# A change to a kernel

A Trainium2 kernel in raw Bass. Each change is traced through the code before it is run; then its result is given, and at the end why.

## The inputs

From the reference program:

~~~python
kernel_name = 'mk_seq_postln_d2_jaxref_r8_7fea7b'
~~~

The reference program's inputs, by name, type and shape:

~~~text
L0_attn_x: float32 [8, 256, 256]
L0_attn_in_proj_w: float32 [768, 256]
L0_attn_in_proj_b: float32 [768]
L0_attn_short_w: float32 [768, 1, 3]
L0_attn_short_b: float32 [768]
L0_attn_mlp_w0: float32 [64, 3]
L0_attn_mlp_b0: float32 [64]
L0_attn_sin_freq: float32 [1, 64]
L0_attn_mlp_w1: float32 [64, 64]
L0_attn_mlp_b1: float32 [64]
L0_attn_mlp_w2: float32 [64, 64]
L0_attn_mlp_b2: float32 [64]
L0_attn_mlp_w3: float32 [256, 64]
L0_attn_filter_bias: float32 [256]
L0_attn_out_proj_w: float32 [256, 256]
L0_attn_out_proj_b: float32 [256]
L0_ffn_W1: float32 [1024, 256]
L0_ffn_W2: float32 [256, 1024]
L0_ffn_W3: float32 [1024, 256]
L1_attn_Wq: float32 [256, 256]
L1_attn_Wk: float32 [256, 64]
L1_attn_Wv: float32 [256, 64]
L1_attn_Wo: float32 [256, 256]
L1_ffn_w_gate: float32 [256, 64]
L1_ffn_w_shared_up: float32 [256, 128]
L1_ffn_w_shared_down: float32 [64, 256]
L1_ffn_w_up: float32 [64, 256, 64]
L1_ffn_w_down: float32 [64, 32, 256]
~~~

## The kernel

This version passes the check below. Parts that the changes do not touch are left out, as marked.

~~~python
from contextlib import ExitStack
import concourse.bass as bass
from concourse import mybir
F32 = mybir.dt.float32
F32R = mybir.dt.float32r
BF16 = mybir.dt.bfloat16
U32 = mybir.dt.uint32
I32 = mybir.dt.int32
ALU = mybir.AluOpType
ACT = mybir.ActivationFunctionType
AX_X = mybir.AxisListType.X
P = 128
NB, L, D = 8, 256, 256
TOK = NB * L
LT = L // P
# ... lines 16 to 23 left out
E, EH, HS = 64, 32, 64
TOPK, CAP = 6, 128
EPT = P // EH
ET = E // EPT
# ... lines 28 to 33 left out
ROUND = 12582912.0
MLP_COLS = (64, 128, 192, 448, 452, 708, 964)
EW = 3 * D + P
NSLOT = E * CAP
CODE, GATE, DEST = D, D + 8, D + 14
RW = D + 20
NOWHERE = 1 << 20
# ... lines 41 to 46 stand in the diff
                 out):
    with ExitStack() as ctx:
        layers_memory = ExitStack()
        def sb(name, shape, dt=F32):
            return layers_memory.enter_context(nc.sbuf_tensor(name, shape, dt))
        def lent(name, shape, dt=F32):
            with nc.sbuf_tensor(name, shape, dt) as buffer:
# ... lines 54 to 58 left out
        xtok = keep_sb("xtok", [P, NB * LT, D])
# ... lines 60 to 63 left out
        scratch = keep_sb("scratch", [P, 1])
# ... lines 65 to 73 left out
        before = keep_sb("before", [P, E], BF16)
# ... lines 75 to 81 left out
        dests_both = keep_sb("dests", [P, 2, LT, TOPK])
# ... lines 83 to 125 left out
        slot_int, own_int, dest_int = x3s[:, 0, 0:E].bitcast(I32), x3s[:, 0, E:2 * E].bitcast(I32), \
            x3s[:, 1, 0:LT * TOPK].bitcast(I32)
# ... lines 128 to 162 left out
        def d_sb(name, shape, dt=F32):
            return keep_sb("mix_" + name, shape, dt)
        wex = d_sb("wex", [P, ET + 1, 3 * D])
        hshared = d_sb("hshared", [HS, TOK])
        gshared = d_sb("gshared", [HS, RTOK])
        vshared = d_sb("vshared", [HS, RTOK])
        gx = d_sb("gx", [P, XBUF, EPT, RW])
        gxT = d_sb("gxT", [P, 2, 2, 2 * D])
        gth = d_sb("gth", [P, 2, CAP])
        gh = d_sb("gh", [P, 2, CAP])
        gy = d_sb("gy", [P, YBUF, EPT, D])
        mine = d_sb("mine", [P, ET, EPT, TOPK])
        both = d_sb("both", [P, ET, EPT, 2, TOPK])
        gate_dest = d_sb("gate_dest", [P, ET, EPT, 2])
        where = d_sb("where", [P, ET, EPT], U32)
# ... lines 178 to 183 stand in the diff
        ps = ctx.enter_context(nc.psum_tensor("ps", [P, 8, 512], F32))
        bank = [ps[:, n, :] for n in range(8)]
        s_mat, s_filt, s_conv, s_u, s_wout, s_x, s_xT, s_w2l, s_wc = (sem("s_" + n) for n in (
            "mat", "filt", "conv", "u", "wout", "x", "xT", "w2l", "wc"))
        s_wb = [sem("s_w1"), sem("s_w3")]
        s_zero, s_sent, s_wex = sem("s_zero"), sem("s_sent"), sem("s_wex")
# ... lines 190 to 192 left out
        s_back = [sem(f"s_back{n}") for n in range(KBUF)]
        s_out = [sem(f"s_out{n}") for n in range(2)]
# ... lines 195 to 201 left out
        i_ids = sem("i_ids")
        i_pads = sem("i_pads")
        i_bout = sem("i_bout")
        names = """a_full a_free a_u a_conv a_vT a_vtok a_Vr a_Yr a_Yi a_yx a_ln a_x1hi a_x1T a_dve a_pool a_var
                   a_rstd a_kept a_Vi b_full b_free b_th b_g b_h b_ln b_x2T b_dve b_pool b_var b_rstd
                   b_kept c_qv c_sq c_ms c_rs c_q c_v c_qt c_qtc c_ktc c_s c_p c_pv c_y c_den c_ssum c_yn c_wo c_ss
# ... lines 208 to 214 stand in the diff
                self.eng, self.s, self.per, self.n = eng, s, per, 0
            def begin(self, b):
                if self.n and self.per is None:
                    self.per = self.n
                self.b, self.n = b, 0
            def link(self, ins):
# ... lines 221 to 224 left out
        def at(eng, name, b, k, per):
            eng.wait_ge(S[name], b * per + k)
        def ago(eng, name, b, k, per):
            if not (isinstance(b, int) and b == 0):
                eng.wait_ge(S[name], (b - 1) * per + k)
        def hold():
            nc.vector.memset(scratch[:, :], 0.0)
        def tiles(b):
            return bass.ds(b * LT, LT)
        def toks(b):
            return bass.ds(b * L, L)
        def halves(t):
            return t.rearrange("p (a n) -> p a n", a=2)
        ORDER = """R.ln1 R.ln2 A.u0 B.up0 C.qv A.u1 R.tr B.up1 A.u2 R.logit B.up2 B.up3 C.q A.vT B.up4
                   B.up5 A.real C.qt A.imag S.send B.up6 C.s0 B.up7 C.s1 A.mix C.p0 C.s2 R.route B.down0 B.down1
                   A.back C.p1 A.out C.s3 C.p2 C.p3 A.ln1 A.ln2 B.down2 C.den B.down3 B.ln1 C.spread
                   B.ln2 A.tr R.pos R.slot C.out0 C.out1 C.square B.tr""".split()
        FIRST = """F.0 A.u0 F.1 F.2 A.u1 F.3 A.u2 A.vT F.4 A.real F.5 F.6 A.imag A.mix A.back A.out A.ln1
                   A.ln2 A.tr F.7""".split()
        LAST_BUT_ONE = """R.ln1 B.up0 C.qv B.up1 B.up2 B.up3 R.ln2 S.send R.tr R.logit C.q B.up4 C.qt B.up5
                          B.up6 C.s0 C.s1 C.p0 C.s2 R.route B.up7 B.down0 B.down1 C.p1 C.s3 C.p2 C.p3
                          C.den B.down2 B.down3 C.spread B.ln1 R.pos R.slot C.out0 C.out1 B.ln2 C.square
                          B.tr""".split()
        LAST = """R.ln1 C.qv R.ln2 R.tr R.logit R.route R.pos C.q S.send H.0 C.qt C.s0 C.s1 C.p0 C.s2 H.1 C.p1 R.slot
                  T.send C.s3 C.p2 C.p3 C.den C.spread H.2 C.out0 C.out1 C.square""".split()
        LAST_ROUTING = "R.ln1 R.ln2 R.tr R.logit R.route R.pos R.slot T.send H.3".split()
        def layers(eng, steps, after_first=None):
# ... lines 252 to 262 left out
            with eng.Fori(4, NB) as i:
                turn(i, i - 1, i - 2, i - 3, i - 4)
            turn(None, NB - 1, NB - 2, NB - 3, NB - 4, LAST_BUT_ONE)
            turn(None, None, NB - 1, NB - 2, NB - 3, LAST)
            turn(None, None, None, NB - 1, None, LAST_ROUTING)
        def sent_before(eng, b):
            if not (isinstance(b, int) and b == 0):
                eng.wait_ge(s_sent, b * 16 * LT * TOPK)
        def first_two_through(eng):
            at(eng, "a_kept", NB - 1, 1, 1)
            at(eng, "b_kept", NB - 1, 1, 1)
            at(eng, "b_x2T", NB - 1, 1, 1)
# ... lines 275 to 278 left out
        def _(sp):
            sp.dma_start(mlp_sb, mlp).then_inc(s_filt, 16)
            sp.dma_start(decay_sb[:, :, :], decay).then_inc(s_filt, 16)
            sp.dma_start(ident_sb[:, :], ident_in).then_inc(s_mat, 16)
            sp.dma_start(mats_sb[:, :, :], mats).then_inc(s_mat, 16)
            sp.dma_start(w2_sb[:, :, :], w2).then_inc(s_w2l, 16)
            sp.dma_start(bout[:, :], b_out).then_inc(s_x, 16)
            sp.dma_start(xtok[:, :, :], x).then_inc(s_x, 16)
            for q, src in enumerate((w1, w3)):
                sp.dma_start(w13raw[:, q, :, :], src).then_inc(s_wb[q], 16)
            for dst, src in ((wqv_sb[:, :, :], wqv), (wg_sb[:, :, :], wgate)):
                sp.dma_start(dst, src).then_inc(s_wc, 16)
            heads = wo.rearrange("(m a s) g d -> a s m g d", m=2, a=2)
            for g in range(2):
                for i in range(4):
                    n = (4 * g + i) * DH
                    sp.dma_start(wo_sb[n:n + DH, :, :], heads[i // 2, 0:DH, :, i % 2 * 2 + g, :]).then_inc(s_wc, 16)
            sp.wait_ge(i_zero, 1)
            zero = send[:, LT - 1, :]
            sp.dma_start(xdisp.rearrange("(p r) w -> p r w", p=P),
                         zero.unsqueeze(1).broadcast_to([P, NSLOT // P, RW])).then_inc(s_zero, 16)
            sp.dma_start(routed.rearrange("(p r) w -> p r w", p=P),
                         zero[:, 0:D].unsqueeze(1).broadcast_to([P, TOK * TOPK // P, D])).then_inc(s_zero, 16)
            first_two_through(sp)
            sp.dma_start(wex[:, ET, :], wexp[ET, :, 0:3 * D]).then_inc(s_wexs, 16)
            sp.dma_start(wex[:, 0:ET, :], wexp[0:ET, :, 0:3 * D].rearrange("j p w -> p j w")).then_inc(s_wex, 16)
            sp.wait_ge(s_sent, NB * 16 * LT * TOPK)
            for j in range(GROUPS):
                if j >= XBUF:
                    sp.wait_ge(s_gy[(j - XBUF) % YBUF], 16 * EPT * ((j - XBUF) // YBUF + 1))
                rows = xdisp[j * EPT * CAP:(j + 1) * EPT * CAP, :].rearrange("(e p) w -> p e w", p=P)
                sp.dma_start(gx[:, j % XBUF, :, :], rows).then_inc(s_gx[j % XBUF], 16)
            for n in range(YBUF):
# ... lines 312 to 319 stand in the diff
                sp.wait_ge(s_out[n], 16 * (NB // 2))
        @block.scalar
        def _(act):
            act.dma_start(conv_sb[:, :], conv).then_inc(s_conv, 16)
            act.dma_start(xT0[:, :, 0:L], xT[:, :, 0:L]).then_inc(s_u, 16)
            act.dma_start(win[:, :, :], w_in).then_inc(s_u, 16)
            act.dma_start(wout[:, :, :], w_out).then_inc(s_wout, 16)
# ... lines 327 to 334 left out
            def a_u(b, part):
                at(act, "a_full", b, part + 1, 9)
                ago(act, "a_yx" if part == 2 else "a_vT", b, 1, 1)
                for q in range(2):
                    m = 4 - 2 * part + q
                    nc.scalar.activation(u[:, m, 2:L + 2], halves(bank[0])[:, q, :], ACT.Identity,
                                         bias=bin_sb[:, m:m + 1])
                    last = nc.scalar.activation(uc[:, m, :], halves(bank[0])[:, q, :], ACT.Identity,
                                                bias=bias2[:, m:m + 1], scale=sw[:, 2, m:m + 1])
                last.then_inc(S["a_u"], 1)
            def a_vtok(b):
                at(act, "a_full", b, 4, 9)
                nc.scalar.activation(vtok[:, :, :], halves(bank[0]), ACT.Copy).then_inc(S["a_vtok"], 1)
            def a_spec(b, k):
                at(act, "a_full", b, 5 + k, 9)
                ago(act, "a_Yr", b, 1, 1)
                ago(act, "a_Yi", b, 1, 1)
                nc.scalar.activation((Vr, Vi)[k][:, :, :], halves(bank[0]), ACT.Copy)\
                    .then_inc(S[("a_Vr", "a_Vi")[k]], 1)
            def a_x1T(b):
                at(act, "a_full", b, 9, 9)
                ago(act, "b_full", b, 8, 10)
                nc.scalar.activation(x1hi[:, :, :], halves(bank[0]), ACT.Copy).then_inc(S["a_x1hi"], 1)
            def b_th(b, h):
# ... lines 359 to 361 left out
                else:
                    ago(act, "b_g", b, h + 7, 8)
                nc.scalar.activation(th[:, h % 2, :], bank[1 + h % 2][:, 0:L], ACT.Tanh, scale=0.5)\
                    .then_inc(S["b_th"], 1)
            def b_x2T(b):
                at(act, "b_full", b, 10, 10)
                ago(act, "c_qv", b, 1, 1)
                nc.scalar.activation(x2T[:, :, :], halves(bank[2]), ACT.Copy).then_inc(S["b_x2T"], 1)
# ... lines 370 to 398 left out
            def c_ss(b):
                at(act, "c_wo", b, 1, 1)
                at(act, "c_ms", b, 1, 1)
                for t in range(LT):
                    last = nc.scalar.activation(sq[:, t, 0:D], halves(bank[5])[:, t, :], ACT.Square,
                                                scale=D ** -0.5)
                last.then_inc(S["c_ss"], 1)
            def c_ynT(b):
                at(act, "c_back", b, 1, 1)
                nc.scalar.activation(ynT[:, :, :], halves(bank[6]), ACT.Copy).then_inc(S["c_ynT"], 1)
            def c_x3(b):
                at(act, "c_tr", b, 1, 1)
                nc.scalar.activation(x3s[:, :, :], halves(bank[5]), ACT.Copy).then_inc(S["c_x3"], 1)
# ... lines 412 to 418 left out
            def c_sc(b):
                at(act, "c_lg", b, 1, 1)
                ago(act, "c_pick", b, 1, 1)
                nc.scalar.activation(rep[:, :, :], bank[5][:, 0:LT * E].rearrange("p (t e) -> p t e", t=LT),
                                     ACT.Tanh, scale=0.5).then_inc(S["c_sc"], 1)
            def h_act(r):
# ... lines 425 to 427 left out
                ago(act, "h_h", r, 1, 1)
                nc.scalar.activation(gshared[:, :], bank[r % 2][0:HS, :], ACT.Tanh, scale=0.5).then_inc(S["h_th"], 1)
                nc.scalar.activation(vshared[:, :], bank[r % 2][HS:2 * HS, :], ACT.Copy).then_inc(S["h_v"], 1)
# ... lines 431 to 445 left out
            def g_tanh(j):
# ... lines 447 to 449 left out
                nc.scalar.activation(gth[:, j % 2, :], bank[j % 2][:, 0:CAP], ACT.Tanh, scale=0.5)\
                    .then_inc(S["g_th"], 1)
            def g_rows(j):
# ... lines 453 to 456 left out
                for i in (0, 1):
                    last = nc.scalar.activation(gy[:, j % YBUF, i, :], bank[4 + i][:, 0:D], ACT.Copy,
                                                scale=gate_dest[:, j, i, 0:1])
                last.then_inc(S["g_ya"], 1)
            g_half(0)
            for j in range(GROUPS):
                if j + 1 < GROUPS:
                    g_half(j + 1)
                g_tanh(j)
                if j:
# ... lines 467 to 472 stand in the diff
        def _(pe):
            mm, tr = nc.tensor.matmul, nc.tensor.transpose
            ident = ident_sb[:, :]
            def f_pe(k):
                if k == 0:
                    pe.wait_ge(s_filt, 32)
                    mm(bank[3][0:FO, 0:L], m0, pos_sb, start=True, stop=True).then_inc(i_pe, 1)
                elif k < 3:
                    pe.wait_ge(i_act, k)
                    mm(bank[3][0:FO, 0:L], (m1, m2)[k - 1], hf, start=True, stop=True).then_inc(i_pe, 1)
                elif k == 3:
                    pe.wait_ge(i_act, 3)
                    for t in range(LT):
                        last = mm(halves(bank[3])[:, t, :], hf[:, t * P:(t + 1) * P], m3, start=True, stop=True)
                    last.then_inc(i_pe, 1)
                else:
                    pe.wait_ge(i_dve, 20)
                    pe.wait_ge(s_mat, 32)
                    for q, (first, wide) in enumerate((("cos_t", "cos_w"), ("msin_t", "msin_w"))):
                        view = halves(bank[1 + q])
                        mm(view[:, 0, :], mat[first], taps[:, 0, :], start=True, stop=True)
                        mm(view[:, 1, :], mat[first], taps[:, 1, :], start=True, stop=False)
                        last = mm(view[:, 1, :], mat[wide], taps[:, 0, :], start=False, stop=True)
                    last.then_inc(i_pe, 1)
            def hadamard():
                pe.wait_ge(i_w2, 6)
                for q in range(HT // 2):
                    mm(bank[4 + q][:, :], mat["had"], w2_tmp[:, 2 * q:2 * q + 2, :].rearrange("p a d -> p (a d)"),
# ... lines 501 to 504 left out
            def a_u(b, part):
# ... lines 506 to 508 left out
                for q in range(2):
                    m = 4 - 2 * part + q
                    for c in range(DT):
                        last = mm(halves(bank[0])[:, q, :], win[:, c, m * P:(m + 1) * P], xT0[:, c, toks(b)],
                                  start=c == 0, stop=c == DT - 1)
                last.then_inc(S["a_full"], 1)
            def a_wait(b, k):
                name, n, per = (("a_x1T", 1, 1), ("a_u", 1, 3), ("a_u", 2, 3), ("a_u", 3, 3), ("a_vtok", 1, 1),
                                ("a_Vr", 1, 1), ("a_Vi", 1, 1), ("a_yx", 1, 1), ("a_free", 1, 1))[k]
                (ago if k == 0 else at)(pe, name, b, n, per)
# ... lines 519 to 677 left out
            def c_pos(b):
# ... lines 679 to 687 left out
                mm(bank[7][:, E:2 * E], onesb[:, :], before[:, :], start=False, stop=True).then_inc(S["c_pos"], 1)
            def h_pe(r):
# ... lines 690 to 695 left out
                for c in range(DT):
                    last = mm(bank[r % 2][:, :], wex[:, ET, c * P:(c + 1) * P], x3T[:, c, r * RTOK:(r + 1) * RTOK],
                              start=c == 0, stop=c == DT - 1)
                last.then_inc(S["h_up"], 1)
            steps = {**{f"F.{k}": lambda _, k=k: f_pe(k) for k in range(5)}, "A.u0": lambda b: a_u(b, 0),
                     "A.u1": lambda b: a_u(b, 1), "A.u2": lambda b: a_u(b, 2), "A.vT": a_vT,
                     "A.real": lambda b: a_dft(b, 0), "A.imag": lambda b: a_dft(b, 1), "A.back": a_idft,
# ... lines 703 to 711 left out
            def g_turn(j):
                pe.wait_ge(s_gx[j % XBUF], 16 * (j // XBUF + 1))
                for h, freed in enumerate(("g_xa", "g_xb")):
                    if j:
                        pe.wait_ge(S[freed], j)
                    for i in (0, 1):
                        for c in range(DT):
                            last = tr(bank[2 + h][:, (i * DT + c) * P:(i * DT + c + 1) * P],
                                      gx[:, j % XBUF, 2 * h + i, c * P:(c + 1) * P], ident)
                    last.then_inc(S["g_tr"], 1)
            def g_up(j):
# ... lines 723 to 729 left out
                for q in range(2):
                    for c in range(DT):
                        for i in range(EPT):
                            cols = slice(q * D + c * P + i * EH, q * D + c * P + (i + 1) * EH)
                            n = (i % 2 * DT + c) * CAP
                            last = mm(bank[j % 2][i * EH:(i + 1) * EH, q * CAP:(q + 1) * CAP], wex[:, j, cols],
                                      gxT[:, j % 2, i // 2, n:n + CAP], start=c == 0, stop=c == DT - 1,
                                      skip_group_check=True)
                last.then_inc(S["g_up"], 1)
            def g_down(j):
                pe.wait_ge(S["g_h"], j + 1)
                if j:
                    pe.wait_ge(S["g_ya"], j)
                    pe.wait_ge(S["g_yb"], j)
                for i in range(EPT):
# ... lines 745 to 750 stand in the diff
                    g_turn(j + 1)
# ... lines 752 to 770 stand in the diff
            setup = Chain(dve, i_dve)
            setup.begin(0)
            dve.wait_ge(s_conv, 16)
            V.memset(u[:, :, 0:2], 0.0).then_inc(i_bias2, 1)
            V.tensor_tensor(bias2[:, :], bin_sb, sw[:, 2, :], ALU.mult).then_inc(i_bias2, 1)
            dve.wait_ge(i_bias2, 2)
            V.tensor_tensor(bias2[:, :], bias2[:, :], sbias, ALU.add).then_inc(i_bias2, 1)
            dve.wait_ge(s_filt, 32)
            def f_argument(k):
                dve.wait_ge(i_pe, k + 1)
                setup.link(V.tensor_scalar(arg, bank[3][0:FO, 0:L], mb[:, k:k + 1], mb[:, 3:4], ALU.add, ALU.mult))
                setup.settle()
                setup.link(V.tensor_scalar(turns, arg, 1.0 / TWO_PI, ROUND, ALU.mult, ALU.add))
                setup.settle()
                setup.link(V.tensor_scalar(turns, turns, ROUND, None, ALU.subtract))
                setup.settle()
                for part in (TWO_PI_HI, TWO_PI_LO):
                    setup.link(V.scalar_tensor_tensor(out=arg, in0=turns, scalar=-part, in1=arg,
                                                      op0=ALU.mult, op1=ALU.add))
                    setup.settle()
                setup.link(V.tensor_scalar(arg, arg, PI_SAFE, -PI_SAFE, ALU.min, ALU.max))
            def f_taps():
                dve.wait_ge(i_pe, 4)
                setup.link(V.tensor_tensor(taps[:, :, :], halves(bank[3]), decay_sb[:, :, :], ALU.mult))
                setup.settle()
                setup.link(V.tensor_tensor(taps[0:1, 0, :], taps[0:1, 0, :], fb, ALU.add))
            def f_spectra():
                dve.wait_ge(i_pe, 5)
                setup.link(V.tensor_copy(Kr[:, :, :], halves(bank[1])))
                setup.link(V.tensor_copy(Ki[:, :, :], halves(bank[2])))
# ... lines 801 to 803 left out
            def w13_rest(q):
                dve.wait_ge(i_w13hi, q + 1)
                V.tensor_tensor(w13lo[:, q, :, :], w13raw[:, q, :, :], w13hi[:, q, :, :].bitcast(F32), ALU.subtract)\
                    .then_inc(i_w13, 1)
            def w2_back():
                for q in range(HT // 2):
                    dve.wait_ge(i_w2pe, q + 1)
                    last = V.tensor_copy(w2_sb[:, 2 * q:2 * q + 2, :], halves(bank[4 + q]))
                last.then_inc(i_w2done, 1)
            chains = {k: Chain(dve, S[k.lower() + "_dve"]) for k in "ABCR"}
            def stats(key, b, rows):
                ch, k = chains[key], key.lower()
                for t in range(LT):
                    ch.link(V.bn_stats(stat[key][:, t, :], rows[:, t, :]))
# ... lines 818 to 822 left out
            def norm(key, b, rows, normed):
                k = key.lower()
                at(dve, k + "_rstd", b, 1, 1)
                for t in range(LT):
                    V.tensor_scalar(normed[:, t, :], rows[:, t, :], mv[key][:, t, 0:1], rstd[key][:, t:t + 1],
                                    ALU.subtract, ALU.mult).then_inc(S[k + "_ln"], 1)
            def a_conv(b, part):
# ... lines 830 to 845 left out
                if part == 1:
                    ch.settle()
                    at(dve, "a_conv", b, 2, 3)
                    V.tensor_tensor(vT[:, :, :], uc[:, 4:6, :], uc[:, 2:4, :], ALU.mult).then_inc(S["a_vT"], 1)
# ... lines 850 to 862 left out
            def a_Yr(b):
# ... lines 864 to 866 left out
                spectrum(b, Yr, Vr, Vi, ALU.subtract).then_inc(S["a_Yr"], 1)
            def a_Yi(b):
                at(dve, "a_Yr", b, 1, 1)
                spectrum(b, Yi, Vi, Vr, ALU.add).then_inc(S["a_Yi"], 1)
            def a_yx(b):
                at(dve, "a_full", b, 7, 9)
                at(dve, "a_conv", b, 3, 3)
                V.tensor_tensor(yx[:, :, :], halves(bank[0]), uc[:, 0:2, :], ALU.mult).then_inc(S["a_yx"], 1)
            def a_ln(b):
# ... lines 876 to 878 left out
                V.tensor_tensor(lnA_in[:, :, :], halves(bank[0]), xtok[:, tiles(b), :],
                                ALU.add).then_inc(S["a_free"], 1)
# ... lines 881 to 890 left out
            def b_h(b, h):
# ... lines 892 to 897 left out
                V.scalar_tensor_tensor(out=hT[:, h, :], in0=th[:, h % 2, :], scalar=1.0, in1=o[:, 0, :],
                                       op0=ALU.add, op1=ALU.mult).then_inc(S["b_g"], 1)
                at(dve, "b_g", b, h + 1, 8)
                V.tensor_tensor(hT[:, h, :], hT[:, h, :], o[:, 1, :], ALU.mult).then_inc(S["b_h"], 1)
# ... lines 902 to 921 left out
            def c_split(b):
# ... lines 923 to 925 left out
                for t in range(LT):
# ... lines 927 to 939 left out
                    V.tensor_tensor(qpad[:, t, :, 2:4, :], q.unsqueeze(2).broadcast_to([P, HQ, 2, DH]),
                                    qpad[:, t, :, 0:2, :].bitcast(F32), ALU.subtract).then_inc(S["c_q"], 1)
# ... lines 942 to 948 left out
            def c_y(b, p):
# ... lines 950 to 952 left out
                V.tensor_copy(yT[:, 2 * p:2 * p + 2, :], halves(bank[7])).then_inc(S["c_y"], 1)
            def c_rden(b):
# ... lines 955 to 959 left out
                for t in range(LT):
                    V.tensor_tensor(ytok[:, t, :].rearrange("p (n d) -> p n d", d=DH), heads[:, t, :, 0:DH],
                                    rden[:, t, :, :].rearrange("p g h -> p (g h)").unsqueeze(2)
                                    .broadcast_to([P, HQ, DH]), ALU.mult).then_inc(S["c_yn"], 1)
            def c_ln(b):
                at(dve, "c_ss", b, 1, 1)
                ago(dve, "c_rms", b, 1, 1)
                V.tensor_reduce(ssq[:, :], sq[:, :, 0:D], AX_X, ALU.add).then_inc(S["c_ssum"], 1)
# ... lines 968 to 1011 left out
            def c_slots(b):
# ... lines 1013 to 1022 left out
                V.tensor_tensor(key[:, :, :], key[:, :, :], kept[:, :, :], ALU.mult).then_inc(S["c_key"], 1)
# ... lines 1024 to 1049 left out
            def h_dve(r):
# ... lines 1051 to 1054 left out
                h = hshared[:, r * RTOK:(r + 1) * RTOK]
                V.scalar_tensor_tensor(out=gshared[:, :], in0=gshared[:, :], scalar=1.0, in1=bank[r % 2][0:HS, :],
                                       op0=ALU.add, op1=ALU.mult).then_inc(S["h_g"], 1)
                at(dve, "h_g", r, 1, 1)
                V.scalar_tensor_tensor(out=h, in0=gshared[:, :], scalar=0.5, in1=vshared[:, :],
                                       op0=ALU.mult, op1=ALU.mult).then_inc(S["h_h"], 1)
            steps = {**f_steps, "A.u0": lambda b: a_conv(b, 0), "A.u1": lambda b: a_conv(b, 1),
                     "A.u2": lambda b: a_conv(b, 2), "A.imag": a_Yr, "A.mix": a_Yi, "A.back": a_yx, "A.ln1": a_ln, "A.ln2": a_ln2,
# ... lines 1063 to 1074 left out
            def g_meta(j):
                dve.wait_ge(s_gx[j % XBUF], 16 * (j // XBUF + 1))
                row = gx[:, j % XBUF, :, :]
                V.tensor_tensor(mine[:, j, :, :], row[:, :, CODE:CODE + TOPK], own[:, j * EPT:(j + 1) * EPT].unsqueeze(2)
                                .broadcast_to([P, EPT, TOPK]), ALU.is_equal).then_inc(S["g_mt"], 1)
                dve.wait_ge(S["g_mt"], 4 * j + 1)
                V.tensor_tensor(both[:, j, :, :, :], row[:, :, GATE:RW].rearrange("p e (q k) -> p e q k", q=2),
                                mine[:, j, :, :].unsqueeze(2).broadcast_to([P, EPT, 2, TOPK]), ALU.mult)\
                    .then_inc(S["g_mt"], 1)
                dve.wait_ge(S["g_mt"], 4 * j + 2)
                V.tensor_reduce(gate_dest[:, j, :, :], both[:, j, :, :, :], AX_X, ALU.add).then_inc(S["g_mt"], 1)
                dve.wait_ge(S["g_mt"], 4 * j + 3)
                V.tensor_scalar(where[:, j, :], gate_dest[:, j, :, 1], float(NOWHERE), None, ALU.add)\
                    .then_inc(S["g_mt"], 1)
            def g_hidden(j):
# ... lines 1090 to 1093 left out
                V.scalar_tensor_tensor(out=h, in0=gth[:, j % 2, :], scalar=1.0, in1=bank[j % 2][:, 0:CAP],
                                       op0=ALU.add, op1=ALU.mult).then_inc(S["g_g"], 1)
                dve.wait_ge(S["g_g"], j + 1)
                V.tensor_tensor(h, h, bank[j % 2][:, CAP:2 * CAP], ALU.mult).then_inc(S["g_h"], 1)
            def g_rows(j):
                dve.wait_ge(S["g_dn"], j + 1)
                if j >= YBUF:
                    dve.wait_ge(s_gy[j % YBUF], 16 * EPT * (j // YBUF))
                for i in (2, 3):
# ... lines 1103 to 1108 stand in the diff
                if j + 1 < GROUPS:
                    g_half(j + 1)
                    g_meta(j + 1)
# ... lines 1112 to 1131 stand in the diff
                at(dve, "e_st", b, 1, 1)
                hold()
# ... lines 1134 to 1151 stand in the diff
            Gp.memset(onesb[:, :], 1.0)
            Gp.memset(before[:, :], 0.0)
            Gp.memset(mhalf[:, :], -0.5)
            Gp.memset(rms_eps[:, :], RMS_EPS)
            Gp.memset(ln_eps[:, :], LN_EPS)
            Gp.memset(send[:, LT - 1, :], 0.0).then_inc(i_zero, 1)
            Gp.memset(dests_step[:, :, :], float(L * TOPK))
            Gp.iota(slot_int[:, :], pattern=[[-CAP, E]], base=NSLOT, channel_multiplier=0)
            Gp.iota(own_int[:, :], pattern=[[-CAP, E]], base=NSLOT, channel_multiplier=-1)
            Gp.iota(dest_int[:, :], pattern=[[P * TOPK, LT], [1, TOPK]], base=-L * TOPK - NOWHERE,
                    channel_multiplier=TOPK).then_inc(i_ids, 1)
            pool.wait_ge(i_ids, 1)
            Gp.tensor_copy(slot_base[:, :], slot_int[:, :])
            Gp.tensor_copy(own[:, :], own_int[:, :])
            Gp.tensor_copy(dests[:, :, :].rearrange("p t k -> p (t k)"), dest_int[:, :]).then_inc(i_ids, 1)
            Gp.memset(kpad[:, :, :, :, :].bitcast(F32), 0.0)
            Gp.memset(vaug[:, :, :, :], 0.0).then_inc(i_pool, 1)
            pool.wait_ge(i_pool, 1)
            Gp.memset(vaug[:, :, :, DH:DH + 1], 1.0)
            pool.wait_ge(s_mat, 32)
            Gp.tensor_copy(identr[:, :], ident_sb[:, :])
            Gp.tensor_copy(trib[:, :], mat["tri"]).then_inc(i_pads, 1)
            def with_bias(some):
                pool.wait_ge(s_x, 32)
                for t in some:
                    last = Gp.tensor_tensor(out=xtok[:, t, :], in0=xtok[:, t, :], in1=bout[:, :], op=ALU.add)
                last.then_inc(i_bout, 1)
            def w2_across():
                pool.wait_ge(s_w2l, 16)
                src, dst = w2_sb, w2_tmp
                for n, step in enumerate((1, 2, 4)):
                    s = src[:, :, :].rearrange("p (o two i) d -> p o two i d", two=2, i=step)
                    d = dst[:, :, :].rearrange("p (o two i) d -> p o two i d", two=2, i=step)
                    for o in range(HT // (2 * step)):
                        Gp.tensor_tensor(out=d[:, o, 0], in0=s[:, o, 0], in1=s[:, o, 1], op=ALU.add)
                        last = Gp.tensor_tensor(out=d[:, o, 1], in0=s[:, o, 0], in1=s[:, o, 1], op=ALU.subtract)
# ... lines 1188 to 1191 left out
            def rstd_of(key, b):
                k = key.lower()
                at(pool, k + "_var", b, 1, 1)
                ago(pool, k + "_ln", b, 2, 2)
                Gp.tensor_tensor(out=rstd[key][:, :], in0=mv[key][:, :, 1], in1=ln_eps[:, :], op=ALU.add)\
                    .then_inc(S[k + "_pool"], 1)
                at(pool, k + "_pool", b, 1, 1)
                Gp.tensor_tensor(out=rstd[key][:, :], in0=rstd[key][:, :], in1=mhalf[:, 0:LT], op=ALU.pow)\
                    .then_inc(S[k + "_rstd"], 1)
            def keep(key, b, src):
                k = key.lower()
                at(pool, k + "_ln", b, 2, 2)
                Gp.tensor_copy(xtok[:, tiles(b), :], src[:, :, :]).then_inc(S[k + "_kept"], 1)
# ... lines 1205 to 1208 left out
            def c_rs(b):
                at(pool, "c_ms", b, 1, 1)
                ago(pool, "c_q", b, 2, 2)
                for t in range(LT):
                    last = Gp.tensor_tensor(out=rs[:, t, :], in0=ms[:, t, :], in1=rms_eps[:, :], op=ALU.add)
                last.then_inc(S["c_pool"], 1)
                at(pool, "c_pool", b, 1, 2)
                for t in range(LT):
                    Gp.tensor_tensor(out=rs[:, t, :], in0=rs[:, t, :], in1=mhalf[:, :], op=ALU.pow)\
                        .then_inc(S["c_rs"], 1)
            def c_rows(b):
                at(pool, "c_ssum", b, 1, 1)
                ago(pool, "c_wod", b, 1, 1)
                Gp.tensor_tensor(out=rms[:, :], in0=ssq[:, :], in1=rms_eps[:, 0:LT], op=ALU.add)\
                    .then_inc(S["c_pool"], 1)
                at(pool, "c_pool", b, 2, 2)
                Gp.tensor_tensor(out=rms[:, :], in0=rms[:, :], in1=mhalf[:, 0:LT], op=ALU.pow).then_inc(S["c_rms"], 1)
            def r_rows(b):
                keep("R", b, lnC)
            def c_before(b):
                at(pool, "c_pos", b, 1, 1)
                Gp.tensor_tensor(out=before[:, :], in0=before[:, :], in1=picked[:, 0, :], op=ALU.add)\
                    .then_inc(S["c_cnt"], 1)
                at(pool, "c_cnt", b, 1, 1)
                Gp.tensor_tensor(out=before[:, :], in0=before[:, :], in1=picked[:, 1, :], op=ALU.add)\
                    .then_inc(S["c_before"], 1)
            def r_send(b):
                at(pool, "c_slot", b, 1, 1)
                at(pool, "c_copy", b, 1, 1)
                ago(pool, "c_ids", b, 2, 2)
                goes = send[:, :, DEST:DEST + TOPK]
                Gp.tensor_tensor(out=goes, in0=dests[:, :, :], in1=dests_step[:, :, :], op=ALU.add)\
                    .then_inc(S["c_ids"], 1)
                at(pool, "c_ids", b, 1, 2)
                Gp.tensor_tensor(out=dests[:, :, :], in0=dests[:, :, :], in1=dests_step[:, :, :], op=ALU.add)\
                    .then_inc(S["c_ids"], 1)
                for t in range(LT):
                    for k in range(TOPK):
                        Gp.indirect_dma_start(
# ... lines 1248 to 1255 left out
            layers(pool, steps, lambda: with_bias(range(LT, NB * LT)))
            for j in range(GROUPS):
                pool.wait_ge(S["g_ya"], j + 1)
                pool.wait_ge(S["g_yb"], j + 1)
                pool.wait_ge(S["g_mt"], 4 * j + 4)
                for i in range(EPT):
                    Gp.indirect_dma_start(
                        out=routed, out_offset=bass.IndirectOffsetOnAxis(ap=where[:, j, i:i + 1], axis=0),
                        in_=gy[:, j % YBUF, i, :], in_offset=None, bounds_check=TOK * TOPK - 1, oob_is_err=False)\
# ... lines 1265 to 1280 stand in the diff
                Gp.tensor_tensor(out=rstdE[:, b % 2, :], in0=rstdE[:, b % 2, :], in1=mhalf[:, 0:LT], op=ALU.pow)\
                    .then_inc(S["e_rstd"], 1)
            for b in range(NB):
                e_half(b)
                if b:
                    e_power(b - 1)
            e_power(NB - 1)
def kernel(**inputs):
# ... lines 1289 to 1294 left out
    def rows(a):
# ... lines 1296 to 1301 left out
    wexp = np.zeros((ET + 1, P, EW), up.dtype)
    for q, part in enumerate((up[:, :, :EH], up[:, :, EH:])):
        a = part.reshape(ET, EPT, DT, P, EH).transpose(0, 3, 2, 1, 4)
        wexp[:ET, :, q * D:(q + 1) * D] = a.reshape(ET, P, D)
    wexp[:ET, :, 2 * D:3 * D] = v["L1_ffn_w_down"].reshape(ET, P, D)
    wexp[:ET, :, 3 * D:] = n[None, :, None] % E == EPT * np.arange(ET)[:, None, None] + n[None, None, :] // EH
    shared = v["L1_ffn_w_shared_up"].reshape(DT, P, 2, HS)
    for c in range(DT):
        for q in range(2):
            wexp[ET, :, c * P + q * HS:c * P + (q + 1) * HS] = shared[c, :, 1 - q]
    wexp[ET, :HS, 2 * D:3 * D] = v["L1_ffn_w_shared_down"]
    x = v["L0_attn_x"].reshape(TOK, D)
    laid = {
        "x": rows(x), "xT": rows(x.T),
        "w_in": rows(v["L0_attn_in_proj_w"].T),
# ... lines 1317 to 1319 left out
        "w_out": rows(v["L0_attn_out_proj_w"].T), "b_out": np.broadcast_to(v["L0_attn_out_proj_b"], (P, D)),
        "w1": rows(v["L0_ffn_W1"].T), "w3": rows(v["L0_ffn_W3"].T), "w2": rows(v["L0_ffn_W2"].T),
        "wqv": rows(np.concatenate([v["L1_attn_Wq"], v["L1_attn_Wv"]], axis=1)),
        "wo": wo_pad.reshape(P, G, D), "wgate": rows(v["L1_ffn_w_gate"]),
# ... lines 1324 to 1367 left out
~~~

## The check

Each version is built for the chip and then run in the instruction-level simulator with its race detector on. The run must end, and the outputs must be finite and agree with the reference within bounds. A version can fail by a data race, a semaphore race, a deadlock, NaN or inf, wrong values, a read of memory that it has not written, or a refusal by the build. The simulator fills memory that was never written with NaN and refuses most reads of bytes that still belong to an earlier tile. The race detector takes semaphore waits and drains, with what follows from them, as order. Queue order serves between TensorE's matmuls and transposes, except in the row-tile case below; on another engine it does not order a compute instruction's write after an earlier compute instruction's read, whatever the distance. It also counts as data races, when nothing orders them, two engines on one PSUM bank and 32-partition quadrant, reads included; two matmuls from different row tiles of one tiling mode into one bank and quadrant; and two Pool instructions in which different Q7 cores both read or both write the same 16 partitions, the cores being counted from each operand's start partition. A wait on an engine's compute instruction covers its earlier compute instructions. Most reads of SBUF or PSUM bytes last written under another tensor's name are refused, padding included.

## Change 1, to the kernel above

~~~diff
--- before.py
+++ after.py
@@ -41,6 +41,8 @@
 ROUNDS = 4
 RTOK = TOK // ROUNDS
 GROUPS = ET
+PE_ROWS = 3
+VECTOR_ROWS = (0, 1)
 XBUF, YBUF, KBUF = 6, 3, 4
 MATS = ["cos_t", "msin_t", "cos_w", "msin_w", "icos", "imsin", "sumsel", "tri", "had"]
 def mixed_kernel(nc, x, xT, w_in, conv, mlp, w_out, b_out, w1, w3, w2, wqv, wo, wgate, ident_in, mats, decay, wexp,
@@ -178,6 +180,7 @@
         back = wex[:, 0:ET, :].rearrange("p (n t a) w -> p n t (a w)", n=KBUF, t=LT)
         half = d_sb("half", [P, 2, LT, D])
         lnE, lnE_in = d_sb("lnE", [P, 2, LT, D]), d_sb("lnE_in", [P, 2, LT, D])
+        nmrE = d_sb("nmrE", [P, 2, LT])
         statE, mvE, rstdE = d_sb("statE", [P, 2, LT, 6]), d_sb("mvE", [P, 2, LT, 2]), d_sb("rstdE", [P, 2, LT])
         xdisp = nc.dram_tensor("xdisp", (NSLOT, RW), F32, kind="Internal").ap()
         routed = nc.dram_tensor("routed", (TOK * TOPK, D), F32, kind="Internal").ap()
@@ -208,7 +211,7 @@
                    c_rms c_wod c_tr c_x3 c_dve c_pool r_pool r_var r_rstd r_kept r_ln c_lg c_sc c_pick c_pos c_key
                    c_slot c_copy c_ids c_before c_cnt r_dve c_rden c_back c_ynT
                    g_mt h_up h_th h_v h_g h_h g_tr g_xa g_xb g_up g_th g_g g_h g_dn g_ya g_yb
-                   e_pe e_half e_p e_sum e_acc e_st e_var e_pow e_rstd e_ln""".split()
+                   e_sh e_x e_pe e_half e_p e_a e_b e_sum e_nmr e_st e_var e_pow e_rstd e_ln""".split()
         S = {n: sem(n) for n in names}
         class Chain:
             def __init__(self, eng, s, per=None):
@@ -312,8 +315,9 @@
                 sp.wait_ge(s_gy[n], 16 * EPT * len(range(n, GROUPS, YBUF)))
             for b in range(NB):
                 if b >= KBUF:
-                    at(sp, "e_pe", b - KBUF, LT, LT)
+                    at(sp, "e_pe", b - KBUF, 1, 1)
                     at(sp, "e_half", b - KBUF, 1, 1)
+                    at(sp, "e_a", b - KBUF, 1, 1)
                 rows = routed[b * L * TOPK:(b + 1) * L * TOPK, :].rearrange("(t p k) d -> p t (k d)", p=P, k=TOPK)
                 sp.dma_start(back[:, b % KBUF, :, :], rows).then_inc(s_back[b % KBUF], 16)
             for n in range(2):
@@ -467,6 +471,13 @@
                     g_rows(j - 1)
             g_rows(GROUPS - 1)
             for b in range(NB):
+                at(act, "e_nmr", b, 1, 1)
+                if b >= 2:
+                    act.wait_ge(s_out[b % 2], 16 * (b // 2))
+                for t in range(LT):
+                    nc.scalar.activation(lnE[:, b % 2, t, :], lnE_in[:, b % 2, t, :], ACT.Identity,
+                                         bias=nmrE[:, b % 2, t:t + 1], scale=rstdE[:, b % 2, t:t + 1])\
+                        .then_inc(S["e_ln"], 1)
                 at(act, "e_ln", b, LT, LT)
                 act.dma_start(out[:, b * LT:(b + 1) * LT, :], lnE[:, b % 2, :, :]).then_inc(s_out[b % 2], 16)
         @block.tensor
@@ -745,6 +756,11 @@
                     k = slice(i * EH, (i + 1) * EH)
                     last = mm(bank[4 + i][:, 0:D], gh[k, j % 2, :], wex[k, j, 2 * D:3 * D], start=True, stop=True)
                 last.then_inc(S["g_dn"], 1)
+            def e_shared(n):
+                if n >= 2:
+                    pe.wait_ge(S["e_x"], n - 1)
+                mm(bank[4 + n % 2][:, D:2 * D], hshared[:, n * P:(n + 1) * P], wex[0:HS, ET, 2 * D:3 * D],
+                   start=True, stop=True).then_inc(S["e_sh"], 1)
             g_turn(0)
             for j in range(GROUPS):
                 if j + 1 < GROUPS:
@@ -752,19 +768,17 @@
                 g_up(j)
                 if j:
                     g_down(j - 1)
+                    e_shared(j - 1)
             g_down(GROUPS - 1)
+            e_shared(NB * LT - 1)
             for b in range(NB):
                 pe.wait_ge(s_back[b % KBUF], 16 * (b // KBUF + 1))
-                for t in range(LT):
-                    n = b * LT + t
-                    if n >= 4:
-                        pe.wait_ge(S["e_sum"], n - 3)
-                    sums = bank[n % 4][:, 0:D]
-                    mm(sums, hshared[:, n * P:(n + 1) * P], wex[0:HS, ET, 2 * D:3 * D], start=True, stop=False)
-                    for k in range(TOPK // 2):
-                        last = mm(sums, ident, back[:, b % KBUF, t, k * D:(k + 1) * D], start=False,
-                                  stop=k == TOPK // 2 - 1)
-                    last.then_inc(S["e_pe"], 1)
+                if b >= 4:
+                    pe.wait_ge(S["e_sum"], b - 3)
+                for k in range(PE_ROWS):
+                    last = mm(bank[b % 4][:, :], ident, back[:, b % KBUF, :, k * D:(k + 1) * D],
+                              start=k == 0, stop=k == PE_ROWS - 1)
+                last.then_inc(S["e_pe"], 1)
         @block.vector
         def _(dve):
             V = nc.vector
@@ -1103,6 +1117,10 @@
                     last = V.tensor_scalar(gy[:, j % YBUF, i, :], bank[4 + i][:, 0:D],
                                            gate_dest[:, j, i, 0:1], None, ALU.mult)
                 last.then_inc(S["g_yb"], 1)
+            def e_shared(n):
+                dve.wait_ge(S["e_sh"], n + 1)
+                V.tensor_tensor(xtok[:, n, :], bank[4 + n % 2][:, D:2 * D], xtok[:, n, :], ALU.add)\
+                    .then_inc(S["e_x"], 1)
             g_half(0)
             g_meta(0)
             for j in range(GROUPS):
@@ -1112,20 +1130,35 @@
                 g_hidden(j)
                 if j:
                     g_rows(j - 1)
+                    e_shared(j - 1)
             g_rows(GROUPS - 1)
+            e_shared(NB * LT - 1)
             def e_sum(b):
                 if b >= 2:
                     at(dve, "e_ln", b - 2, LT, LT)
-                for t in range(LT):
-                    n = b * LT + t
-                    dve.wait_ge(S["e_pe"], n + 1)
-                    V.tensor_tensor(lnE_in[:, b % 2, t, :], bank[n % 4][:, 0:D], xtok[:, n, :], ALU.add)\
-                        .then_inc(S["e_sum"], 1)
-                dve.wait_ge(S["e_sum"], (b + 1) * LT)
-                at(dve, "e_half", b, 1, 1)
-                V.tensor_tensor(lnE_in[:, b % 2, :, :], lnE_in[:, b % 2, :, :], half[:, b % 2, :, :], ALU.add)\
-                    .then_inc(S["e_acc"], 1)
-                at(dve, "e_acc", b, 1, 1)
+                else:
+                    dve.wait_ge(S["e_x"], NB * LT)
+                total = lnE_in[:, b % 2, :, :]
+                more = VECTOR_ROWS[b % 2]
+                if more:
+                    dve.wait_ge(s_back[b % KBUF], 16 * (b // KBUF + 1))
+                    V.tensor_tensor(total, back[:, b % KBUF, :, (TOPK - 1) * D:TOPK * D], xtok[:, tiles(b), :], ALU.add)\
+                        .then_inc(S["e_a"], 1)
+                    at(dve, "e_a", b, 1, 1)
+                    at(dve, "e_half", b, 1, 1)
+                    V.tensor_tensor(total, half[:, b % 2, :, :], total, ALU.add).then_inc(S["e_b"], 1)
+                else:
+                    at(dve, "e_half", b, 1, 1)
+                    V.tensor_tensor(total, half[:, b % 2, :, :], xtok[:, tiles(b), :], ALU.add)\
+                        .then_inc(S["e_b"], 1)
+                    at(dve, "e_b", b, 1, 1)
+                    V.memset(scratch[:, :], 0.0).then_inc(S["e_a"], 1)
+                if b:
+                    e_nmr(b - 1)
+                at(dve, "e_b", b, 1, 1)
+                at(dve, "e_pe", b, 1, 1)
+                V.tensor_tensor(total, halves(bank[b % 4]), total, ALU.add).then_inc(S["e_sum"], 1)
+                at(dve, "e_sum", b, 1, 1)
                 for t in range(LT):
                     last = V.bn_stats(statE[:, b % 2, t, :], lnE_in[:, b % 2, t, :])
                 last.then_inc(S["e_st"], 1)
@@ -1134,18 +1167,13 @@
                 for t in range(LT):
                     last = V.bn_aggr(mvE[:, b % 2, t, :], statE[:, b % 2, t, :])
                 last.then_inc(S["e_var"], 1)
-            def e_norm(b):
+            def e_nmr(b):
                 at(dve, "e_rstd", b, 1, 1)
-                if b >= 2:
-                    dve.wait_ge(s_out[b % 2], 16 * (b // 2))
-                for t in range(LT):
-                    V.tensor_scalar(lnE[:, b % 2, t, :], lnE_in[:, b % 2, t, :], mvE[:, b % 2, t, 0:1],
-                                    rstdE[:, b % 2, t:t + 1], ALU.subtract, ALU.mult).then_inc(S["e_ln"], 1)
+                V.scalar_tensor_tensor(out=nmrE[:, b % 2, :], in0=mvE[:, b % 2, :, 0], scalar=-1.0,
+                                       in1=rstdE[:, b % 2, :], op0=ALU.mult, op1=ALU.mult).then_inc(S["e_nmr"], 1)
             for b in range(NB):
                 e_sum(b)
-                if b:
-                    e_norm(b - 1)
-            e_norm(NB - 1)
+            e_nmr(NB - 1)
         @block.gpsimd
         def _(pool):
             Gp = nc.gpsimd
@@ -1265,16 +1293,20 @@
                         .then_inc(s_gy[j % YBUF], 16)
             def e_half(b):
                 pool.wait_ge(s_back[b % KBUF], 16 * (b // KBUF + 1))
-                ago(pool, "e_acc", b, 0, 1)
-                k = TOPK // 2
-                rows = [back[:, b % KBUF, :, n * D:(n + 1) * D] for n in range(k, TOPK)]
-                Gp.tensor_tensor(out=half[:, b % 2, :, :], in0=rows[0], in1=rows[1], op=ALU.add)\
-                    .then_inc(S["e_p"], 1)
-                at(pool, "e_p", b, 1, 1)
-                Gp.tensor_tensor(out=half[:, b % 2, :, :], in0=half[:, b % 2, :, :], in1=rows[2], op=ALU.add)\
-                    .then_inc(S["e_half"], 1)
+                if b >= 2:
+                    at(pool, "e_b", b - 2, 1, 1)
+                rows = [back[:, b % KBUF, :, n * D:(n + 1) * D] for n in range(PE_ROWS, TOPK - VECTOR_ROWS[b % 2])]
+                total = half[:, b % 2, :, :]
+                if len(rows) == 2:
+                    Gp.tensor_tensor(out=total, in0=rows[0], in1=rows[1], op=ALU.add).then_inc(S["e_half"], 1)
+                else:
+                    Gp.tensor_tensor(out=total, in0=rows[0], in1=rows[1], op=ALU.add).then_inc(S["e_p"], 1)
+                    pool.wait_ge(S["e_p"], b // 2 + 1)
+                    Gp.tensor_tensor(out=total, in0=total, in1=rows[2], op=ALU.add).then_inc(S["e_half"], 1)
             def e_power(b):
                 at(pool, "e_var", b, 1, 1)
+                if b >= 2:
+                    at(pool, "e_ln", b - 2, LT, LT)
                 Gp.tensor_tensor(out=rstdE[:, b % 2, :], in0=mvE[:, b % 2, :, 1], in1=ln_eps[:, :], op=ALU.add)\
                     .then_inc(S["e_pow"], 1)
                 at(pool, "e_pow", b, 1, 1)
~~~

### Trace

1. Hunks in order.
- Constants PE_ROWS = 3 and VECTOR_ROWS = (0, 1).
- New SBUF tensor nmrE [P,2,LT]. New semaphores e_sh, e_x, e_a, e_b, e_nmr; e_acc goes.
- SP: the reload of back waits on e_pe with one count per b, on e_half and on e_a.
- ACT: the final normalisation moves here (lnE from lnE_in, nmrE, rstdE), incrementing e_ln.
- PE: e_shared(n) writes bank[4 + n % 2] columns 256:512 after each g_down. The per-b sum uses bank[b % 4], all 512 columns, with three matmuls.
- DVE: e_shared(n) adds that half bank into xtok. e_sum is rebuilt, e_nmr replaces e_norm.
- Pool: e_half takes rows 3..5 or 3..4, and e_power gets a wait on e_ln.

2. Values. Even b: PE takes rows 0,1,2, Pool rows 3,4,5, DVE none. Odd b: PE 0,1,2, Pool 3,4, DVE row 5. Each row counts once, plus xtok with the shared part. ACT computes rstd*x + (-mean*rstd), which equals the old result. The rhs `back[:, b % KBUF, :, k*D:(k+1)*D]` is [P,2,256], 512 columns, one bank. Values hold.

3. Counts of e_p. Only even b increments it; at b=0 the wait is 1, at b=4 it is 3, at b=6 it is 4. These match the third, fourth and earlier increments. e_half increments once in both branches, e_a and e_b once per b in both branches of e_sum. The SP wait for b=4 needs e_pe 1, e_half 1, e_a 1. For even b no DVE read of back exists, so the memset carrying e_a guards nothing but keeps the count.

4. Can the tail deadlock? DVE e_sum(2) waits for e_ln 2, from ACT after e_nmr(0), issued inside e_sum(1). e_nmr(0) waits for e_rstd 1, from Pool e_power(0), which follows e_half(1) and waits for e_var 1 from e_sum(0). e_half(1) needs only s_back[1]. At b=7, e_half(7) waits for e_b 6 from e_sum(5), and e_power(6) waits for e_var 7 and for e_ln of b=4. Nothing points forward, so the tail drains.

5. Can e_shared deadlock? PE e_shared(n) waits for e_x n-1, produced by DVE e_shared(n-2). For n=2 (PE iteration j=3) that is DVE e_shared(0) in iteration j=1, which needs e_sh 1, already issued. At n=15 e_x 14 comes from DVE iteration j=14. The totals are 16 for both, and `dve.wait_ge(S["e_x"], NB * LT)` asks for 16. No cycle.

6. Inputs of e_shared. hshared is written by DVE in h_dve. PE g_down(0) waits for g_h 1, a later DVE instruction, and a wait covers earlier ones. xtok was written by Pool through keep; the DVE g_meta wait on s_gx follows SP's wait on s_sent, whose DMAs Pool issued. Pool's last keep relative to them lies in the schedule "R.ln2 ... T.send"; part of that is left out, and it carries no visible fault.

7. PSUM banks of e_shared. Does anything else touch banks 4 and 5 then? g_down(j) writes bank[4+i] columns 0:256, all 128 partitions. ACT g_rows(j) reads `bank[4 + i][:, 0:D]` for i in (0, 1), so banks 4 and 5. PE e_shared(j) writes bank 4 for even j and bank 5 for odd j, all 128 partitions, columns 256:512. The columns are disjoint, but the bank and all four quadrants are shared. The Trainium skill's PSUM page states that a TensorE write against a ScalarE read on one bank and quadrant collides even at disjoint columns.

8. Is there an order between them? Take n=0. On PE: g_up(1), g_down(0) with g_dn to 1, then e_shared(0) with no wait at all, writing bank 4. ACT g_rows(0) must follow g_dn 1 and reads bank 4; its finish raises g_ya to 1. PE waits for g_ya 1 only in g_down(1), after e_shared(0). So the read is not before the write. Is the write before the read? ACT would need a wait on e_sh, on something PE does later, or on something DVE does after its own wait on e_sh. e_sh is a new name, and the only wait on it is DVE's `dve.wait_ge(S["e_sh"], n + 1)`. Lines 453 to 456 of ACT g_rows are left out and untouched by the diff, so they cannot name e_sh. A wait there on g_up 3 or g_dn 2 would close a cycle, since g_down(1) waits for g_ya 1.

9. A middle trip, n=8: PE g_down(8) waits for g_ya 8, covering ACT rows up to j=7. e_shared(8) then waits for e_x 7, DVE's e_shared(6). DVE g_rows(7) and e_shared(6) say nothing about ACT g_rows(8). The bank 4 write and the ACT read of bank 4 at j=8 are unordered again. The last, n=15, is the same with bank 5.

10. The second pair: DVE e_shared(n) reads bank 4 + n % 2 after e_sh n+1, while ACT g_rows(n) reads that bank after g_dn n+1. Before it on DVE comes g_rows(n), which waits for g_dn and s_gy of an older group. No wait on g_ya n+1 is printed, so two engines read one bank and quadrant unordered; the check counts reads too.

11. Row tiles: g_down i=1 is a 32-row tile at 32 into bank 5; e_shared has K=64 at row 0, another tiling mode, so the same-mode rule does not name it. Both are single groups with start and stop, so cleared has_written bits cost nothing.

12. Main sum: bank[b % 4] for b<4 starts after s_back, which follows all s_gy and so all reads by ACT and DVE of the expert phase. For b≥4, e_sum b-3 covers the read of that bank. ACT rewrites lnE after s_out, and rstdE and nmrE are reused after e_ln. On Pool, `at(pool, "e_ln", b - 2, LT, LT)` protects rstdE; the nmrE write of b follows e_sum(b)'s e_ln wait for b-2. These close.

13. Weighing: the tail is sound in values and counts. The expert phase has PE writing bank 4 or 5 while ACT may read it, with no semaphore path either way, from n=0 on every group, and a DVE read alongside ACT's. The forecast is a data race by PSUM bank conflict, met at the first e_shared.

Verdict before the run: it fails with a data race (chance of passing: 5 in 100).

### Result

The version failed with a data race.

~~~text
PsumBankConflict: PSUM bank conflict (core 0): Activation READ(ps) and the earlier PE WRITE(ps) both use PSUM bank 4, partitions 0-31, and nothing orders them: the earlier instruction is PE instruction #1964 and engine Activation is only synchronized with PE instructions through #1963.
Prior Instruction I-2760 :  PE Matmult out=[dt.float32@ps_set+2304:[[4096, 128], [1, 256]]] in=[dt.float32@mix_wex_set+12800:[[13056, 64], [1, 256]], dt.float32@mix_hshared_set:[[2048, 64], [1, 128]]] start_tensor_calc=True stop_tensor_calc=True tile_size=(64, 128) tile_position=(0, 0)  update:S[e_sh]++1
Current Instruction I-822 : ACT Activation wait:S[g_mt]>=4 out=[dt.float32@mix_gy_set:[[3072, 128], [1, 256]]] in=[dt.float32@ps_set+2048:[[4096, 128], [1, 256]], 0, dt.float32@mix_gate_dest_set:[[128, 128], [1, 1]], 0] func=ActivationFunctionType.Copy 
~~~

## Trying a fix

Steps 7 to 10 found it. PE #1964 is e_shared(0), the Matmult at ps+2304, bank 4 columns 256:512. ACT I-822 reads ps+2048 with 256 columns in g_rows(0) and is synchronized with PE only through #1963, g_down(0). Step 10's DVE read and g_down(n+1)'s rewrite are equally unordered.

~~~diff
--- before.py
+++ after.py
@@ -760,5 +760,5 @@
                 if n >= 2:
                     pe.wait_ge(S["e_x"], n - 1)
-                mm(bank[4 + n % 2][:, D:2 * D], hshared[:, n * P:(n + 1) * P], wex[0:HS, ET, 2 * D:3 * D],
+                mm(bank[n % 2][:, D:2 * D], hshared[:, n * P:(n + 1) * P], wex[0:HS, ET, 2 * D:3 * D],
                    start=True, stop=True).then_inc(S["e_sh"], 1)
             g_turn(0)
@@ -766,4 +766,6 @@
                 if j + 1 < GROUPS:
                     g_turn(j + 1)
+                if j >= 2:
+                    pe.wait_ge(S["e_x"], j - 1)
                 g_up(j)
                 if j:
@@ -772,4 +774,5 @@
             g_down(GROUPS - 1)
             e_shared(NB * LT - 1)
+            pe.wait_ge(S["e_x"], NB * LT)
             for b in range(NB):
                 pe.wait_ge(s_back[b % KBUF], 16 * (b // KBUF + 1))
@@ -1120,5 +1123,5 @@
             def e_shared(n):
                 dve.wait_ge(S["e_sh"], n + 1)
-                V.tensor_tensor(xtok[:, n, :], bank[4 + n % 2][:, D:2 * D], xtok[:, n, :], ALU.add)\
+                V.tensor_tensor(xtok[:, n, :], bank[n % 2][:, D:2 * D], xtok[:, n, :], ALU.add)\
                     .then_inc(S["e_x"], 1)
             g_half(0)
~~~

Bank n % 2 is idle once g_down(n) has waited for g_h n+1, provided g_hidden waits for g_th, which is likely in left-out lines. The wait for e_x j-1 keeps g_up(j) behind DVE e_shared(j-2), whose inputs PE issued in iteration j-1, so no cycle appears. The final wait for 16 guards the tail's bank 1. The main risk left is an untested fault in the rebuilt tail, which the early stop hid; its printed waits close. Chance of passing: 85 in 100.

The patched version passed the check.

The run confirms the patch. It cures the fault: the product moves to bank n % 2, whose readers finish before `g_h` n+1, as the try guessed from left-out waits. It adds an order that the shared bank needs: `g_up(j)` now waits for `e_x` j-1, which leaves the older wait in PE's `e_shared` redundant. The closing wait for `e_x` 16 was not tested alone. The patched version was not run on a chip.

## Why change 1 failed

Two engines may not use one PSUM bank and 32-partition quadrant without an order, reads included, even at disjoint columns; the message applies this, and the Trainium skill's PSUM page states it.

Before the change only `g_down` wrote banks 4 and 5 in the expert phase, behind `g_ya` and `g_yb`, with the readers behind `g_dn`. The shared product came later, behind `s_back`.

On a chip the result can be wrong whenever the two accesses overlap in time: the page measured a PE write against a ScalarE read at disjoint columns as `PSUM_COLLISION`, with status 1004 and mostly wrong data for the reader. This kernel was not run on a chip.

The trace in hindsight. Steps 7 and 8 decided it: same bank, `e_shared(0)` issued without a wait, and only DVE waiting on `e_sh`.

Step 8 is false in "A wait there on g_up 3 ... would close a cycle". PE issues `g_up(2)` before `g_down(1)`, so the `g_ya` 1 wait does not hold back `g_up` 3; the argument fits `g_dn` 2 only. ACT's waits there are left out; the message settles them, synchronization ending at #1963.

Step 12 is false in "all reads by ACT and DVE of the expert phase": DVE's `e_shared(15)` read follows `g_yb` 16, so `s_back` does not cover it. In the failing version it reads bank 5, outside banks 0 to 3. In the patched version it reads bank 1, which the tail rewrites at b = 1, so PE's closing wait for `e_x` 16 is needed there.

Step 10's second fault, DVE and ACT reading one bank, was not reported. The patched version lacks it, since DVE reads the product from bank n % 2 while ACT's `g_rows` reads banks 4 and 5.

To carry over. When a matmul is moved into unused columns of a PSUM bank, list every access to that bank and quadrant, and find an order, one way or the other, between each access of another engine and the matmul, and between the new read of the product and each access of an engine other than the reader's, TensorE's other writes included; disjoint columns give no protection between two engines within a bank and quadrant.
